# A change to a kernel

A Trainium2 kernel in raw Bass. Each change is traced through the code before it is run; then its result is given, and at the end why.

## The inputs

From the reference program:

~~~python
kernel_name = 'mk_decoder_postln_d1_seqx_r8_f287f1'
~~~

The reference program's inputs, by name, type and shape:

~~~text
x: float32 [32, 64, 128]
ctx_1024: float32 [32, 64, 128]
L0_attn_wq_sem: float32 [128, 64]
L0_attn_wk_sem: float32 [128, 64]
L0_attn_wq_geo: float32 [128, 64]
L0_attn_wk_geo: float32 [128, 64]
L0_attn_wv: float32 [128, 128]
L0_attn_wo: float32 [128, 128]
L0_attn_k_sem_null: float32 [64]
L0_attn_k_geo_null: float32 [64]
L0_attn_v_null: float32 [128]
L0_xattn_Wq: float32 [128, 128]
L0_xattn_bq: float32 [128]
L0_xattn_Wk: float32 [128, 128]
L0_xattn_bk: float32 [128]
L0_xattn_Wv: float32 [128, 128]
L0_xattn_bv: float32 [128]
L0_xattn_Wo: float32 [128, 128]
L0_xattn_bo: float32 [128]
L0_ffn_W1: float32 [8, 128, 512]
L0_ffn_b1: float32 [8, 512]
L0_ffn_W2: float32 [8, 512, 128]
L0_ffn_b2: float32 [8, 128]
L0_ffn_Wr: float32 [128, 8]
L0_ffn_br: float32 [8]
~~~

## The kernel

This version passes the check below. Parts that the changes do not touch are left out, as marked.

~~~python
from contextlib import ExitStack
import numpy as np
import concourse.bass as bass
from concourse import mybir
ALU = mybir.AluOpType
ACT = mybir.ActivationFunctionType
AX = mybir.AxisListType
F32 = mybir.dt.float32
BF16 = mybir.dt.bfloat16
I32 = mybir.dt.int32
U32 = mybir.dt.uint32
P = 128
B, T, D = 32, 64, 128
H, HD = 16, 8
E, F = 8, 512
NT = B * T // P
BPT = P // T
EPS = 1e-5
STRIPS, HPS = 4, 4
FC = F // P
SLOTS = (NT * P + E * (P - 1)) // P
REGION = NT * P + P
ROW = D + 2
NO_TOKEN = 1 << 20
SCALE = 0.5
# ... lines 26 to 33 stand in the diff
for _n, _w in CONSTS:
    COL[_n] = (_at, _at + _w)
    _at += _w
NCONST = _at
FIRST_CONSTS = COL["chan8"][0]
class Tile:
    def __init__(self, c, i=None, U=1):
        self.c, self.i, self.U = c, i, U
        self.n = c if i is None else i * U + c
    def __add__(self, k):
        return Tile(self.c + k, self.i, self.U)
    def ring(self, size):
        return self.c % size
    def turn(self, size):
        return self.c // size if self.i is None else self.i * (self.U // size) + self.c // size
def run_steps(eng, step, total, U, tail):
    looped = (total - tail) // U
    with eng.Fori(0, looped) as i:
        for c in range(U):
            step(Tile(c, i, U), False)
    for n in range(looped * U, total):
        step(Tile(n), True)
def decoder_layer(nc, a, out):
    with ExitStack() as ctx:
        def sb(name, shape, dt=F32):
            return ctx.enter_context(nc.sbuf_tensor(name, shape, dt))
        def sem(name):
            return ctx.enter_context(nc.semaphore(name))
# ... lines 62 to 72 stand in the diff
        x_all, ctxT = sb("x_all", [P, NT, D]), sb("ctxT", [P, B * T])
        pad_row = sb("pad_row", [P, ROW])
        token_ids = sb("token_ids", [P, NT], I32)
        def const(name, parts=P):
            lo, hi = COL[name]
# ... lines 78 to 93 stand in the diff
        stats2 = sb("stats2", [P, NT, 6])
        var_eps, rstd = sb("var_eps", [P, 2, NT]), sb("rstd", [P, 2, NT])
        sumT, sqk = sb("sumT", [P, 2, B]), sb("sqk", [P, 3, B])
# ... lines 97 to 114 left out
        gxT, hid, gel, gelT = sb("gxT", [P, 2, P]), sb("hid", [P, 2, F]), sb("gel", [P, 2, F]), sb("gelT", [P, 2, F])
        z, z_stats, z_mv, z_rstd = sb("z", [P, 2, D]), sb("z_stats", [P, 2, 6]), sb("z_mv", [P, 2, 2]), sb("z_rstd", [P, 2, 2])
        z_out = sb("z_out", [P, RING, D])
# ... lines 118 to 126 stand in the diff
            eps2_ready rstd2_ready x2_ready x2T_done x2T_ready logits_done lg_ready lmax_ready ld_ready lex_ready
            lsum_ready gate_ready eq_ready eqr_ready first_ready onehot_ready ranks_done counts_done slot1 slot2
            slot3 slots_ready cnt_ready row_at_ready empties_in route scattered scattered_last ef_ready e_ready
# ... lines 130 to 134 left out
        def count_first(eng, *values):
            values = [v if isinstance(v, int) else eng.to_reg(v) for v in values]
            eng.wait_ge(S["consts_in"], 16)
            return values if len(values) > 1 else values[0]
# ... lines 139 to 146 left out
        def circulants(engine, g):
            shape = [P, 4, 16, 8]
            engine.tensor_tensor(circ[:, 4 * g:4 * g + 4, :].rearrange("p t (a r) -> p t a r", r=8),
                                 const("band").rearrange("p (a r) -> p a r", r=8).unsqueeze(1).to_broadcast(shape),
                                 w_perm[:, :].rearrange("p (t r) -> p t r", r=8)[:, 4 * g:4 * g + 4, :].unsqueeze(2).to_broadcast(shape),
                                 ALU.mult).then_inc(S["circ_ready" if g == 0 else "circ_rest_ready"], 1)
        def add_empties(eng, experts_here):
            eng.wait_ge(S["cnt_ready"], 1)
# ... lines 155 to 169 stand in the diff
        def _(sp):
            def load_x(t):
                if t.i is not None or t.c >= 4:
                    sp.wait_ge(S["v_done"], t.n - 3)
                sp.dma_start(xT[:, t.ring(4), :], a["xT"][:, bass.ds(t.n * P, P)]).then_inc(x_in[t.ring(4)], 16)
            sp.dma_start(wqk[:, :], a["wqk"]).then_inc(S["wqk_in"], 16)
            load_x(Tile(0))
            sp.dma_start(consts[:, 0:FIRST_CONSTS], a["consts"][:, 0:FIRST_CONSTS]).then_inc(S["consts_in"], 16)
# ... lines 178 to 184 stand in the diff
            sp.dma_start(xattn_w[:, :, :], a["xattn_w"]).then_inc(S["weights_in"], 16)
            sp.dma_start(bo_bc[:, :], a["bo"].partition_broadcast(P)).then_inc(S["weights_in"], 16)
            sp.dma_start(ctxT[:, :], a["ctxT"]).then_inc(S["ctxT_in"], 16)
            sp.dma_start(x_all[:, :, :], a["x"].rearrange("(t p) d -> p t d", p=P)).then_inc(S["x_all_in"], 16)
            sp.dma_start(consts[:, FIRST_CONSTS:], a["consts"][:, FIRST_CONSTS:]).then_inc(S["late_consts_in"], 16)
            sp.dma_start(wr[:, :], a["wr"]).then_inc(S["router_in"], 16)
            sp.dma_start(br_bc[:, :], a["br"].partition_broadcast(P)).then_inc(S["router_in"], 16)
            sp.dma_start(token_ids[:, :], a["token_ids"]).then_inc(S["ids_in"], 16)
            sp.dma_start(pad_row[:, :], a["pad_row"].partition_broadcast(P)).then_inc(S["pad_row_in"], 16)
            sp.wait_ge(S["pad_row_in"], 16)
            sp.dma_start(rows_dram[E * REGION:, :], pad_row[:, :]).then_inc(S["empties_in"], 16)
# ... lines 196 to 198 left out
            sp.dma_start(w1[:, :], a["w1"]).then_inc(S["ffn_in"], 16)
            sp.dma_start(w2[:, :], a["w2"]).then_inc(S["ffn_in"], 16)
            sp.dma_start(b1_bc[:, :], a["b1"].partition_broadcast(P)).then_inc(S["ffn_in"], 16)
            sp.dma_start(b2_bc[:, :], a["b2"].partition_broadcast(P)).then_inc(S["ffn_in"], 16)
            def load_rows(t, static, row=None):
                r = t.ring(RING)
                row = sp.value_load(row_at[0:1, bass.ds(t.n, 1)], min_val=0, max_val=E * REGION) if row is None else row
                if not static or t.c >= RING:
                    sp.wait_ge(S["token_taken"], t.n - (RING - 1))
                sp.dma_start(g_rows[:, r, :], rows_dram[bass.ds(row, P), :]).then_inc(gathered[r], 16)
            add_empties(sp, range(E // 2))
            sp.wait_ge(S["row_at_ready"], 1)
            first_rows = [sp.value_load(row_at[0:1, n:n + 1], min_val=0, max_val=E * REGION) for n in range(RING)]
            sp.wait_ge(S["empties_in"], 16 * (E + 1))
            sp.wait_ge(S["scattered"], 16 * (NT - 4))
            sp.wait_ge(S["scattered_last"], 16 * 4)
# ... lines 215 to 217 left out
            with sp.Fori(0, n0) as i:
                for c in range(RING, 2 * RING):
                    load_rows(Tile(c, i, RING), False)
            for n in range(RING + RING * n0, SLOTS):
                load_rows(Tile(n), True)
# ... lines 223 to 273 stand in the diff
            circulants(nc.gpsimd, 2)
            circulants(nc.gpsimd, 3)
            for g in range(GROUPS - 1):
                inverse_std(1, mv2, g, "agg2_ready", "eps2_ready", "rstd2_ready")
            for g in range(GROUPS):
                if g == 1:
                    inverse_std(1, mv2, GROUPS - 1, "agg2_ready", "eps2_ready", "rstd2_ready")
                pool.wait_ge(S["slots_ready"], g + 1)
                pool.wait_ge(S["gate_ready"], g + 1)
                for t in range(4 * g, 4 * g + 4):
                    pool.indirect_dma_start(out=rows_dram, out_offset=bass.IndirectOffsetOnAxis(ap=slots[:, t:t + 1], axis=0),
                                            in_=rows[:, t, :], in_offset=None, bounds_check=E * REGION - 1,
                                            oob_is_err=False).then_inc(S["scattered" if g < GROUPS - 1 else "scattered_last"], 16)
            def deviation(t):
                r = t.ring(2)
                turn = count_first(pool, t.n + 1)
                pool.wait_ge(S["z_agg"], turn)
                nc.gpsimd.tensor_scalar(z_rstd[:, r, 0:1], z_mv[:, r, 1:2], EPS, None, ALU.add).then_inc(S["z_eps"], 1)
                pool.wait_ge(S["z_eps"], t.n + 1)
                nc.gpsimd.tensor_tensor(z_rstd[:, r, 1:2], z_rstd[:, r, 0:1], const("minus_half")[:, 0:1], ALU.pow).then_inc(S["z_rs"], 1)
            def store(t):
                q = t.ring(RING)
                turn = count_first(pool, t.n + 1)
                pool.wait_ge(S["z_ready"], turn)
# ... lines 298 to 304 left out
            run_steps(pool, finish_tile, SLOTS - 1, RING, 0)
            store(Tile(SLOTS - 1))
            for r in range(RING):
                pool.wait_ge(stored[r], 16 * ((SLOTS - 1 - r) // RING + 1))
        @block.tensor
# ... lines 310 to 317 stand in the diff
                pe.wait_ge(S["rope_done"], t.n + 1)
                if t.i is not None or t.c >= 1:
                    pe.wait_ge(S["v_ready"], t.n)
                nc.tensor.transpose(qkT_ps[:, 0:128], roped[:, r, 0:128], ident)
                nc.tensor.transpose(qkT_ps[:, 128:256], roped[:, r, 128:256], ident)
                for b in range(BPT):
                    for half in range(2):
# ... lines 325 to 376 stand in the diff
                nc.tensor.matmul(ps[:, 6, 0:128], xattn_w[:, 2, :], xattn_w[:, 3, :], start=True, stop=True)
                pe.wait_ge(S["bv_ready"], 1)
                nc.tensor.matmul(ps[:, 6, 128:256], bv_bc[:, :], xattn_w[:, 3, :], start=True, stop=True).then_inc(S["bvo_done"], 1)
            def context(g):
                bank = 6 if g == 1 else 4 + g
                if g == 0:
                    pe.wait_ge(S["ctxT_in"], 16)
                    pe.wait_ge(S["wvo_ready"], 1)
                    pe.wait_ge(S["bvo_ready"], 1)
                nc.tensor.matmul(ps[:, bank, :], ident, bvo[:, :].unsqueeze(1).to_broadcast([P, 4, P]), start=True, stop=False, skip_group_check=True)
                for c in range(4):
                    t = 4 * g + c
                    last = nc.tensor.matmul(ps[:, bank, c * P:(c + 1) * P], ctxT[:, t * P:(t + 1) * P], wvo[:, :],
                                            start=False, stop=True, skip_group_check=True)
                last.then_inc(S["cw_done"], 1)
# ... lines 392 to 394 left out
            pe.wait_ge(S["attn_in"], 16 * 4)
            turn_qk(Tile(0))
# ... lines 397 to 426 stand in the diff
                attn_step(Tile(n), True)
                if n == 0:
                    context(1)
                    pe.wait_ge(S["cw_ready"], 2)
            with pe.Fori(0, (NT - 8) // 4) as i:
                for c in range(4, 8):
                    attn_step(Tile(c, i, 4), False)
            for n in range(NT - 4, NT):
                attn_step(Tile(n), True)
            def sums(g):
                for t in range(4 * g, 4 * g + 4):
                    pe.wait_ge(S["x1_ready"], t + 1)
                    last = nc.tensor.matmul(ps[:, 0, BPT * t:BPT * (t + 1)], y_all[:, t, :], const("batch_ind"), start=True, stop=True)
                last.then_inc(S["sums_ready"], 1)
# ... lines 441 to 452 stand in the diff
            nc.tensor.matmul(ps[:, 2, 0:B], xattn_w[:, 1, :], sumT[:, 0, :], start=True, stop=True)
            nc.tensor.matmul(ps[:, 2, B:2 * B], xattn_w[:, 0, :], sumT[:, 1, :], start=True, stop=True).then_inc(S["sqk_done"], 1)
            pe.wait_ge(S["prod_ready"], 1)
            nc.tensor.matmul(ps[0:B, 3, 0:8], sqk[:, 2, :], const("chan8"), start=True, stop=True).then_inc(S["mean_done"], 1)
            pe.wait_ge(S["wt_ready"], 1)
            nc.tensor.matmul(ps[:, 3, 128:256], const("batch_rows", B), w_tiles[:, :], start=True, stop=True).then_inc(S["wtok_done"], 1)
            context(2)
            for g in range(GROUPS):
# ... lines 461 to 467 left out
                for c in range(4):
                    t = 4 * g + c
                    last = nc.tensor.matmul(ps[:, 4 + g, c * P:(c + 1) * P], circ[:, t, :], cw[:, t, :], start=True, stop=True)
                last.then_inc(S["mix_done"], 1)
            def turn_x2(g):
                for c in range(4):
                    pe.wait_ge(S["x2_ready"], 4 * g + c + 1)
                    last = nc.tensor.transpose(ps[:, 4 + g, c * P:(c + 1) * P], rows[:, 4 * g + c, 0:D], ident)
                last.then_inc(S["x2T_done"], 1)
            def router(g):
                pe.wait_ge(S["x2T_ready"], g + 1)
                for c in range(4):
                    last = nc.tensor.matmul(ps[:, g, c * E:(c + 1) * E], x2T[:, 4 * g + c, :], wr[:, :], start=True, stop=True)
                last.then_inc(S["logits_done"], 1)
            def ranks(g):
# ... lines 483 to 485 left out
                last = nc.tensor.matmul(ranks_ps, tri_b, oh, start=True, stop=False, skip_group_check=True)
                for s in range(1, 4):
                    last = nc.tensor.matmul(ranks_ps[:, E * s:], ones_b, oh[:, 0:E * (4 - s)], start=False, stop=True, skip_group_check=True)
                for t in range(4 * g):
                    last = nc.tensor.matmul(ranks_ps, ones_b, onehot[:, t:t + 1, :].to_broadcast([P, 4, E]),
                                            start=False, stop=True, skip_group_check=True)
                last.then_inc(S["ranks_done"], 1)
# ... lines 493 to 504 left out
            for t in range(NT):
                last = nc.tensor.matmul(ps[:, 0, 0:E], ones_b, onehot[:, t, :], start=(t == 0), stop=(t == NT - 1))
# ... lines 507 to 523 left out
            def turn_hidden(t):
                r = t.ring(2)
                pe.wait_ge(S["gel_ready"], t.n + 1)
                for c in range(FC):
                    last = nc.tensor.transpose(ps[:, 2 + r, c * P:(c + 1) * P], gel[:, r, c * P:(c + 1) * P], ident)
                last.then_inc(S["gelT_done"], 1)
            def down(t, static):
# ... lines 531 to 535 left out
                for c in range(FC):
                    last = nc.tensor.matmul(y_ps(r), gelT[:, r, c * P:(c + 1) * P], w2[:, bass.ds(e * (FC * D) + c * D, D)],
                                            start=(c == 0), stop=(c == FC - 1))
                last.then_inc(S["down_done"], 1)
# ... lines 540 to 567 left out
        def _(act):
            def copy(o, i):
# ... lines 570 to 579 stand in the diff
            def take_qv(t):
                r = t.ring(2)
                act.wait_ge(S["v_done"], t.n + 1)
                copy(qkT[:, r, :], qkT_ps).then_inc(S["qkT_ready"], 1)
                for half in range(2):
                    rows_h = slice(64 * half, 64 * half + 64)
                    dst = v_blocks[rows_h, t.ring(4), :].rearrange("p (g w) -> p g w", w=PAIR)
                    src = v_ps[rows_h, :].rearrange("p (g w) -> p g w", w=2 * HD)
                    last = copy(dst[:, :, half * (HD + 1):half * (HD + 1) + HD], src[:, :, half * HD:half * HD + HD])
                last.then_inc(S["v_ready"], 1)
            def exponent(t, half):
                cols_h = slice(512 * half, 512 * half + 512 + H * half)
                act.wait_ge(used[half], t.n + 1)
                nc.scalar.activation(probs[:, t.ring(2), cols_h], probs[:, t.ring(2), cols_h], ACT.Exp, scale=SCALE).then_inc(exped[half], 1)
            act.wait_ge(S["blocks_zero"], 1)
            def take_group(target, g, bank, done, ready):
                act.wait_ge(S[done], g + 1)
                copy(target[:, 4 * g:4 * g + 4, :].rearrange("p a b -> p (a b)"), ps[:, bank, :]).then_inc(S[ready], 1)
# ... lines 598 to 603 left out
            def attn_step(t, static):
                if not static or t.c >= 2:
                    take_attnT(t + -2)
                take_probsT(t, 0)
                if not static or t.c + 1 < NT:
                    exponent(t + 1, 0)
                take_probsT(t, 1)
                if not static or t.c + 3 < NT:
                    take_qv(t + 3)
                if not static or t.c + 1 < NT:
                    exponent(t + 1, 1)
# ... lines 615 to 645 left out
            def take_rows(t):
                act.wait_ge(S["gxT_done"], t.n + 1)
                copy(gxT[:, t.ring(2), :], ps[:, 4 + t.ring(2), 0:P]).then_inc(S["gxT_ready"], 1)
# ... lines 649 to 652 left out
            def take_hidden(t):
                r = t.ring(2)
                act.wait_ge(S["gelT_done"], t.n + 1)
                copy(gelT[:, r, :], ps[:, 2 + r, :]).then_inc(S["gelT_ready"], 1)
# ... lines 657 to 668 left out
        def _(dve):
# ... lines 670 to 675 left out
            def rope(t):
                r = t.ring(2)
                dve.wait_ge(S["proj_done"], t.n + 1)
                main = proj_ps[:, 0:256].rearrange("p (h c) -> p h c", c=HD)
                ra = roped[:, r, :].rearrange("p (h c) -> p h c", c=HD)
                rb = rope_b[:, r, :].rearrange("p (h c) -> p h c", c=4)
                v.tensor_tensor(ra, main, const("cos8").unsqueeze(1).to_broadcast([P, 2 * H, HD]), ALU.mult)
                for a in (0, 2):
# ... lines 684 to 709 stand in the diff
                                rden[:, r, :].unsqueeze(2).to_broadcast([P, H, HD]), ALU.mult).then_inc(S["attn_ready"], 1)
            def residual(t):
                y = y_all[:, bass.ds(t.n, 1), :].squeeze(1)
                dve.wait_ge(S["wo_done"], t.n + 1)
                v.tensor_tensor(y, wo_ps, x_all[:, bass.ds(t.n, 1), :].squeeze(1), ALU.add).then_inc(S["wo_used"], 1)
            def statistics(t):
                turn = count_first(dve, t.n + 1)
                dve.wait_ge(S["wo_used"], turn)
                v.bn_stats(stats[:, bass.ds(t.n, 1), :].squeeze(1), y_all[:, bass.ds(t.n, 1), :].squeeze(1)).then_inc(S["y_all_ready"], 1)
            v.memset(v_blocks[:, :, :], 0.0).then_inc(S["blocks_clear"], 1)
            dve.wait_ge(S["blocks_clear"], 1)
            for half in range(2):
                ones_at = v_blocks[64 * half:64 * half + 64, :, :].rearrange("p r (g w) -> p (r g) w", w=PAIR)[:, :, half * (HD + 1) + HD]
                last = v.memset(ones_at, 1.0)
            last.then_inc(S["blocks_zero"], 1)
# ... lines 725 to 753 stand in the diff
            v.tensor_copy(tri_b, const("earlier"))
# ... lines 755 to 772 stand in the diff
                for c in range(4, 8):
                    attn_step(Tile(c, i, 4), False)
# ... lines 775 to 778 left out
            def normalized(k, mean_var, source, target, t, done):
                v.tensor_scalar(target, source[:, t, :], mean_var[:, t, 0:1], rstd[:, k, t:t + 1],
                                ALU.subtract, ALU.mult).then_inc(S[done], 1)
            def first_norm(g):
                dve.wait_ge(S["rstd_ready"], g + 1)
                for t in range(4 * g, 4 * g + 4):
                    normalized(0, mv, y_all, y_all[:, t, :], t, "x1_ready")
            for n in range(NT - 4, NT):
                attn_step(Tile(n), True)
                if n < NT - 1:
# ... lines 789 to 796 stand in the diff
                statistics(Tile(n))
            aggregate(stats, mv, GROUPS - 1, "y_all_ready", "agg_ready")
            first_norm(GROUPS - 1)
            dve.wait_ge(S["sums_ready"], GROUPS)
            v.tensor_copy(sumT[:, 1, :], ps[:, 0, 0:B]).then_inc(S["sumT_ready"], 1)
            v.tensor_scalar(cols[:, 1:3], cols[:, 1:3], float(T), None, ALU.mult).then_inc(S["sk_ready"], 1)
            dve.wait_ge(S["sqk_done"], 1)
            dve.wait_ge(S["sk_ready"], 1)
            v.tensor_scalar(sqk[:, 0, :], ps[:, 2, 0:B], cols[:, 2:3], 1.0 / (H * T), ALU.add, ALU.mult).then_inc(S["sq_ready"], 1)
            dve.wait_ge(S["sq_ready"], 1)
            v.scalar_tensor_tensor(sqk[:, 2, :], ps[:, 2, B:2 * B], cols[:, 1:2], sqk[:, 0, :], ALU.add, ALU.mult).then_inc(S["prod_ready"], 1)
            dve.wait_ge(S["mean_done"], 1)
            mean = ps[0:B, 3, 0:8]
            v.tensor_reduce(wcol[:, 0:1], mean, AX.X, ALU.max).then_inc(S["m_max"], 1)
            dve.wait_ge(S["m_max"], 1)
            v.tensor_scalar(wsm[:, 0, :], mean, wcol[:, 0:1], None, ALU.subtract).then_inc(S["m_sub"], 1)
            dve.wait_ge(S["m_exp"], 1)
            v.tensor_reduce(wcol[:, 1:2], wsm[:, 1, :], AX.X, ALU.add).then_inc(S["m_sum"], 1)
# ... lines 815 to 817 left out
            v.tensor_scalar(wsm[:, 2, :], wsm[:, 1, :], wcol[:, 2:3], None, ALU.mult).then_inc(S["w_ready"], 1)
            dve.wait_ge(S["w_ready"], 1)
            v.tensor_tensor(w_tiles[:, :].rearrange("p (t c) -> p t c", c=8), const("batch_tile", B).rearrange("p (t c) -> p t c", c=8),
                            wsm[:, 2, :].unsqueeze(1).to_broadcast([B, NT, 8]), ALU.mult).then_inc(S["wt_ready"], 1)
# ... lines 822 to 824 left out
            def permute(half):
# ... lines 826 to 828 left out
                v.tensor_tensor(taps, w_tok[:, :].rearrange("p (t c) -> p t c", c=8)[:, tiles, :].unsqueeze(2).to_broadcast([P, n, 8, 8]),
                                const("tap_of").rearrange("p (r c) -> p r c", c=8).unsqueeze(1).to_broadcast([P, n, 8, 8]),
                                ALU.mult).then_inc(S["wtaps"], 1)
                dve.wait_ge(S["wtaps"], half + 1)
                v.tensor_reduce(w_perm[:, :].rearrange("p (t r) -> p t r", r=8)[:, tiles, :], taps, AX.X, ALU.add).then_inc(S["wperm_ready"], 1)
# ... lines 834 to 955 left out
            def z_statistics(t, static):
                r = t.ring(2)
                turn = count_first(dve, t.n + 1)
# ... lines 959 to 962 left out
                turn = count_first(dve, t.n + 1)
                dve.wait_ge(S["z_st"], turn)
# ... lines 965 to 984 left out
def shape_constants():
# ... lines 986 to 997 left out
    c["batch_tile"] = (p[:, None] // BPT == p[None] // 8)
    c["tap_of"] = ((p[:, None, None] - np.arange(8)[None, :, None]) % 8 == np.arange(8)[None, None]).reshape(P, 64)
    c["band"] = (p[:, None] // T == p[None] // T) & ((p[:, None] - p[None]) % T < 8)
    c["batch_ind"] = (p[:, None] // T == np.arange(BPT)[None])
    c["rev8"] = np.broadcast_to(8 - np.arange(8)[None], (P, 8))
    c["thresholds"] = np.broadcast_to(P * np.arange(16)[None], (P, 16))
# ... lines 1004 to 1010 stand in the diff
    c["earlier"] = p[:, None] < p[None]
    f32 = np.concatenate([c[n].astype(np.float32) for n, _ in CONSTS], 1)
    ids = (P * np.arange(NT)[None] + p[:, None]).astype(np.int32)
    pad = np.zeros(ROW, np.int32)
    pad[D + 1] = NO_TOKEN
    return f32, ids, pad.view(np.float32)
def kernel(**inputs):
# ... lines 1018 to 1021 left out
    L = "L0_attn_"
    def headed(geo, sem):
        return np.concatenate([geo.reshape(-1, H, 4), sem.reshape(-1, H, 4)], 2).reshape(-1, P)
# ... lines 1025 to 1027 left out
    knull = headed(g[L + "k_geo_null"][None], g[L + "k_sem_null"][None])[0]
    arrays = {
        "consts": f32, "token_ids": ids, "pad_row": pad,
        "x": x, "xT": x.T, "ctxT": g["ctx_1024"].reshape(B * T, D).T,
        "wqk": np.concatenate([headed(g[L + "wq_geo"], g[L + "wq_sem"]), headed(g[L + "wk_geo"], g[L + "wk_sem"])], 1),
# ... lines 1033 to 1047 left out
~~~

## The check

Each version is built for the chip and then run in the instruction-level simulator with its race detector on. The run must end, and the outputs must be finite and agree with the reference within bounds. A version can fail by a data race, a semaphore race, a deadlock, NaN or inf, wrong values, a read of memory that it has not written, or a refusal by the build. The simulator fills memory that was never written with NaN and refuses most reads of bytes that still belong to an earlier tile.

## Change 1, to the kernel above

~~~diff
--- before.py
+++ after.py
@@ -26,8 +26,9 @@
 RING = 6
 GROUPS = NT // 4
 PAIR = 2 * (HD + 1)
+KW = T + 1
 CONSTS = [("ident", 128), ("cos8", 8), ("sin4", 4), ("strip", 4), ("strip_head", 4), ("head16", 16), ("causal", T),
-          ("same_pos", T), ("chan8", 8), ("batch_rows", 128), ("batch_tile", 128), ("tap_of", 64),
+          ("chan8", 8), ("batch_rows", 128), ("batch_tile", 128), ("tap_of", 64),
           ("band", 128), ("batch_ind", 2), ("rev8", 8), ("thresholds", 16), ("upto8", 64), ("region_at", E), ("slot_row", SLOTS),
           ("slot_j", SLOTS), ("minus_half", 16), ("earlier", P)]
 COL, _at = {}, 0
@@ -62,11 +63,11 @@
         rows_dram = nc.dram_tensor("token_rows", (E * REGION + P, ROW), F32, kind="Internal").ap()
         ps = ctx.enter_context(nc.psum_tensor("ps", [P, 8, 512], F32))
         consts = sb("consts", [P, NCONST])
-        cb = sb("cb", [P, 2 * P], BF16)
+        cb = sb("cb", [P, 3 * P + KW], BF16)
         wqk, wv, wo = sb("wqk", [P, 256]), sb("wv", [P, P]), sb("wo", [P, P])
         xattn_w = sb("xattn_w", [P, 4, P])
         cols = sb("cols", [P, 4])
-        vnull_bc, bo_bc = sb("vnull_bc", [16, P]), sb("bo_bc", [P, P])
+        vnull_bc, bo_bc = sb("vnull_bc", [P, P]), sb("bo_bc", [P, P])
         wr, br_bc = sb("wr", [P, E]), sb("br_bc", [P, E])
         w1, w2 = sb("w1", [P, E * F]), sb("w2", [P, E * FC * D])
         b1_bc, b2_bc = sb("b1_bc", [P, E * F]), sb("b2_bc", [P, E * D])
@@ -78,16 +79,17 @@
             return consts[0:parts, lo:hi]
         ident = const("ident")
         tri_b, ones_b = cb[:, 0:P], cb[:, P:2 * P]
-        knull, vnull = sb("knull", [P, H]), sb("vnull", [H, H * (HD + 1)])
+        ident_b, causal_b = cb[:, 2 * P:3 * P], cb[:, 3 * P:3 * P + KW]
+        vnull = sb("vnull", [P, H * (HD + 1)])
         bv_bc, wvo, bvo = sb("bv_bc", [P, P]), sb("wvo", [P, P]), sb("bvo", [P, P])
         xT = sb("xT", [P, 4, P])
         roped, rope_b = sb("roped", [P, 2, 256]), sb("rope_b", [P, 2, 128])
-        qkT, q_strips, k4 = sb("qkT", [P, 2, 2 * P]), sb("q_strips", [P, 2, STRIPS, P]), sb("k4", [P, 2, 2, BPT, HPS, T])
+        qkT, k4 = sb("qkT", [P, 2, 2 * P]), sb("k4", [P, 2, BPT, HPS, KW])
         v_blocks = sb("v_blocks", [P, 4, BPT * 8 * PAIR])
-        null_s = sb("null_s", [P, 2, H])
-        row_max, row_max2 = sb("row_max", [P, 2, H]), sb("row_max2", [P, 2, H])
+        row_max = sb("row_max", [P, 2, H])
         probs = sb("probs", [P, 2, H * T + H])
-        probsT, nullT = sb("probsT", [P, 2, 8, P]), sb("nullT", [16, 2, P])
+        probsT = sb("probsT", [P, 2, 8, P])
+        null_v, weighed = sb("null_v", [P, 2, H * (HD + 1)]), sb("weighed", [P, 2, H * (HD + 1)])
         rden, attn, attnT = sb("rden", [P, 2, H]), sb("attn", [P, 2, P]), sb("attnT", [P, 2, P])
         y_all, y2_all = sb("y_all", [P, NT, D]), sb("y2_all", [P, NT, D])
         stats, mv, mv2 = sb("stats", [P, NT, 6]), sb("mv", [P, NT, 2]), sb("mv2", [P, NT, 2])
@@ -118,9 +120,8 @@
         S = {name: sem(name) for name in """
             wqk_in consts_in late_consts_in router_in weights_in attn_in x_in0 x_in1 x_in2 x_in3 x_all_in ctxT_in
             ffn_in ids_in pad_row_in mask_ready blocks_clear blocks_zero knull_ready vnull_ready bv_ready
-            wvo_ready bvo_done bvo_ready proj_done rope_b_done rope_done v_done qkT_ready null_taken k4_ready
-            v_ready null_done exp0 exp1 scored0 scored1 used0 used1 max_a0 max_a1 max0 max1 probsT_done0
-            probsT_done1 probsT_ready attn_done attn_r attn_ready attnT_done attnT_ready wo_done wo_used
+            wvo_ready bvo_done bvo_ready proj_done rope_b_done rope_done v_done qkT_ready k4_ready
+            v_ready exp0 exp1 scored used0 used1 max_ready probsT_done probsT_ready null_v_ready attn_done attn_w attn_r attn_ready attnT_done attnT_ready wo_done wo_used
             y_all_ready agg_ready eps_ready rstd_ready x1_ready sums_ready sumT_ready sqk_done sk_ready sq_ready
             prod_ready mean_done m_max m_sub m_exp m_sum m_rec w_ready wt_ready wtok_done wtok_ready wtaps
             wperm_ready cw_done cw_ready circ_ready circ_rest_ready mix_done y2_ready y2_stats agg2_ready
@@ -155,15 +156,13 @@
             for e in experts_here:
                 count = eng.value_load(cnt_i[0:1, e:e + 1], min_val=0, max_val=NT * P)
                 eng.dma_start(rows_dram[bass.ds(count + e * REGION, P), :], pad_row[:, :]).then_inc(S["empties_in"], 16)
-        scored, used, max_a, maxed, exped = ([S[f"{k}{half}"] for half in range(2)] for k in ("scored", "used", "max_a", "max", "exp"))
-        probsT_done = [S["probsT_done0"], S["probsT_done1"]]
+        used, exped = ([S[f"{k}{half}"] for half in range(2)] for k in ("used", "exp"))
         gathered = [S[f"gathered{r}"] for r in range(RING)]
         stored = [S[f"out_st{r}"] for r in range(RING)]
-        scores_ps = [ps[:, half, :].rearrange("p (h k) -> p h k", k=T) for half in range(2)]
-        nullT_ps, wo_ps = ps[0:16, 2, 0:P], ps[:, 2, 128:256]
-        probsT_ps = [ps[:, 4 + half, :] for half in range(2)]
+        strips_ps = ps[:, 0:STRIPS, 0:HPS * KW].rearrange("p s (h k) -> p s h k", k=KW)
+        probsT_ps = ps[:, 4, :]
+        proj_ps, wo_ps = ps[:, 5, 0:256], ps[:, 5, 256:384]
         attn_ps, attnT_ps = ps[:, 6, 0:H * (HD + 1)], ps[:, 6, 256:384]
-        proj_ps, null_ps = ps[:, 3, 0:256], ps[:, 3, 256:256 + H]
         qkT_ps, v_ps = ps[:, 7, 0:256], ps[:, 7, 256:512]
         block = ctx.enter_context(nc.Block())
         @block.sync
@@ -178,7 +177,7 @@
             sp.dma_start(wv[:, :], a["wv"]).then_inc(S["attn_in"], 16)
             load_x(Tile(1))
             sp.dma_start(cols[:, :], a["cols"]).then_inc(S["attn_in"], 16)
-            sp.dma_start(vnull_bc[:, :], a["v_null"].partition_broadcast(16)).then_inc(S["attn_in"], 16)
+            sp.dma_start(vnull_bc[:, :], a["v_null"].partition_broadcast(P)).then_inc(S["attn_in"], 16)
             load_x(Tile(2))
             sp.dma_start(wo[:, :], a["wo"]).then_inc(S["attn_in"], 16)
             load_x(Tile(3))
@@ -223,51 +222,62 @@
         @block.gpsimd
         def _(pool):
             def rope_add(t):
-                turn, blocks = count_first(pool, t.n + 1, t.n * 4)
+                turn, blocks = count_first(pool, t.n + 1, t.n)
                 pool.wait_ge(S["rope_b_done"], turn)
                 if t.i is not None or t.c >= 2:
                     pool.wait_ge(S["k4_ready"], blocks)
                 r = t.ring(2)
                 ra = roped[:, r, :].rearrange("p (h c) -> p h c", c=HD)[:, :, 0:4]
                 nc.gpsimd.tensor_tensor(ra, ra, rope_b[:, r, :].rearrange("p (h c) -> p h c", c=4), ALU.add).then_inc(S["rope_done"], 1)
-            def qk_blocks(t):
+            def k_blocks(t):
                 turn = count_first(pool, t.n + 1)
                 pool.wait_ge(S["qkT_ready"], turn)
-                pool.wait_ge(S["rope_done"], 2 if t.i is None and t.c == 0 else turn)
-                r = t.ring(2)
-                for half in range(2):
-                    rows_h = slice(64 * half, 64 * half + 64)
-                    strips = slice(2 * half, 2 * half + 2)
-                    nc.gpsimd.tensor_tensor(q_strips[rows_h, r, strips, :], qkT[rows_h, r, 0:P].unsqueeze(1).to_broadcast([64, 2, P]),
-                                            const("strip")[rows_h, strips].unsqueeze(2).to_broadcast([64, 2, P]), ALU.mult).then_inc(S["k4_ready"], 1)
-                    src = qkT[rows_h, r, P:2 * P].rearrange("p (b k) -> p b k", b=BPT).unsqueeze(2).to_broadcast([64, BPT, HPS, T])
-                    m = const("strip_head")[rows_h, :].unsqueeze(1).unsqueeze(3).to_broadcast([64, BPT, HPS, T])
-                    nc.gpsimd.tensor_tensor(k4[rows_h, r, half, :, :, :], src, m, ALU.mult).then_inc(S["k4_ready"], 1)
+                r = t.ring(2)
+                src = qkT[:, r, P:2 * P].rearrange("p (b k) -> p b k", b=BPT).unsqueeze(2).to_broadcast([P, BPT, HPS, T])
+                m = const("strip_head").unsqueeze(1).unsqueeze(3).to_broadcast([P, BPT, HPS, T])
+                nc.gpsimd.tensor_tensor(k4[:, r, :, :, 0:T], src, m, ALU.mult).then_inc(S["k4_ready"], 1)
+            def null_values(t):
+                turn, before = count_first(pool, t.n + 1, t.n - 1 if t.i is not None or t.c >= 2 else 0)
+                pool.wait_ge(exped[1], turn)
+                if t.i is not None or t.c >= 2:
+                    pool.wait_ge(S["attn_w"], before)
+                r = t.ring(2)
+                weights = probs[:, r, H * T:H * T + H].unsqueeze(2).to_broadcast([P, H, HD + 1])
+                nc.gpsimd.tensor_tensor(null_v[:, r, :].rearrange("p (h w) -> p h w", w=HD + 1), weights,
+                                        vnull[:, :].rearrange("p (h w) -> p h w", w=HD + 1), ALU.mult).then_inc(S["null_v_ready"], 1)
             rope_add(Tile(0))
             rope_add(Tile(1))
-            pool.wait_ge(S["mask_ready"], 1)
-            qk_blocks(Tile(0))
-            qk_blocks(Tile(1))
+            k_blocks(Tile(0))
+            k_blocks(Tile(1))
             rope_add(Tile(2))
-            qk_blocks(Tile(2))
+            k_blocks(Tile(2))
             rope_add(Tile(3))
+            pool.wait_ge(S["vnull_ready"], 1)
             def attn_step(t, static):
-                qk_blocks(t + 3)
+                null_values(t)
+                if not static or t.c + 3 < NT:
+                    k_blocks(t + 3)
                 if not static or t.c + 4 < NT:
                     rope_add(t + 4)
-            run_steps(pool, attn_step, NT - 3, 4, 1)
+            for n in range(4):
+                attn_step(Tile(n), True)
+            with pool.Fori(0, (NT - 8) // 4) as i:
+                for c in range(4, 8):
+                    attn_step(Tile(c, i, 4), False)
             def inverse_std(k, mean_var, g, ready, eps_done, done):
                 tiles = slice(4 * g, 4 * g + 4)
                 pool.wait_ge(S[ready], 4 * g + 4)
                 nc.gpsimd.tensor_scalar(var_eps[:, k, tiles], mean_var[:, tiles, 1], EPS, None, ALU.add).then_inc(S[eps_done], 1)
                 pool.wait_ge(S[eps_done], g + 1)
                 nc.gpsimd.tensor_tensor(rstd[:, k, tiles], var_eps[:, k, tiles], const("minus_half")[:, tiles], ALU.pow).then_inc(S[done], 1)
-            pool.wait_ge(S["k4_ready"], 4 * NT)
             pool.wait_ge(S["ids_in"], 16)
             nc.gpsimd.tensor_copy(rows[:, :, D + 1:D + 2].bitcast(I32).squeeze(2), token_ids[:, :])
             pool.wait_ge(S["late_consts_in"], 16)
-            for g in range(GROUPS):
-                inverse_std(0, mv, g, "agg_ready", "eps_ready", "rstd_ready")
+            for n in range(NT - 4, NT):
+                attn_step(Tile(n), True)
+                if n >= NT - 3:
+                    inverse_std(0, mv, n - (NT - 3), "agg_ready", "eps_ready", "rstd_ready")
+            inverse_std(0, mv, GROUPS - 1, "agg_ready", "eps_ready", "rstd_ready")
             pool.wait_ge(S["wperm_ready"], 1)
             circulants(nc.gpsimd, 1)
             pool.wait_ge(S["wperm_ready"], 2)
@@ -310,8 +320,8 @@
         def _(pe):
             def project(t):
                 pe.wait_ge(x_in[t.ring(4)], (t.turn(4) + 1) * 16)
-                if t.i is not None or t.c >= 2:
-                    pe.wait_ge(S["null_taken"], 1 if t.i is None and t.c == 2 else t.n - 2)
+                if t.i is not None or t.c >= 1:
+                    pe.wait_ge(S["rope_b_done"], t.n)
                 nc.tensor.matmul(proj_ps, xT[:, t.ring(4), :], wqk[:, :], start=True, stop=True).then_inc(S["proj_done"], 1)
             def turn_qk(t):
                 r = t.ring(2)
@@ -325,52 +335,50 @@
                         last = nc.tensor.matmul(v_ps[64 * half:64 * half + 64, b * P:(b + 1) * P], xT[:, t.ring(4), b * T:(b + 1) * T],
                                                 wv[:, :], start=True, stop=True)
                 last.then_inc(S["v_done"], 1)
-            def scores(t, half):
-                r = t.ring(2)
-                if half == 0:
-                    pe.wait_ge(S["k4_ready"], (t + 1).n * 4)
+            def scores(t):
+                r = t.ring(2)
                 if t.i is not None or t.c >= 1:
-                    pe.wait_ge(used[half], t.n)
-                for s in range(2):
+                    pe.wait_ge(used[0], t.n)
+                    pe.wait_ge(used[1], t.n)
+                for s in range(STRIPS):
+                    nc.tensor.matmul(ps[:, s, 0:HPS * KW], ident_b, causal_b.unsqueeze(1).to_broadcast([P, HPS, KW]),
+                                     start=True, stop=False, skip_group_check=True)
+                pe.wait_ge(S["k4_ready"], (t + 1).n)
+                for s in range(STRIPS):
+                    rows_s = slice(32 * s, 32 * s + 32)
                     for b in range(BPT):
-                        last = nc.tensor.matmul(ps[b * T:(b + 1) * T, half, 256 * s:256 * s + 256],
-                                                q_strips[:, r, 2 * half + s, b * T:(b + 1) * T],
-                                                k4[:, r, half, b, :, :], start=True, stop=True)
-                last.then_inc(scored[half], 1)
-                if half == 0:
-                    pe.wait_ge(S["rope_b_done"], t.n + 3 if t.i is not None else 2 if t.c == 0 else min(t.c + 3, NT))
-                    nc.tensor.matmul(null_ps, qkT[:, r, 0:P], knull[:, :], start=True, stop=True).then_inc(S["null_done"], 1)
+                        last = nc.tensor.matmul(ps[b * T:(b + 1) * T, s, 0:HPS * KW], qkT[rows_s, r, b * T:(b + 1) * T],
+                                                k4[rows_s, r, b, :, :].rearrange("p h k -> p (h k)"),
+                                                start=False, stop=True, skip_group_check=True)
+                last.then_inc(S["scored"], 1)
             def turn_probs(t, half):
                 r = t.ring(2)
                 pe.wait_ge(exped[half], t.n + 1)
-                if half == 0 and (t.i is not None or t.c >= 1):
-                    pe.wait_ge(S["probsT_ready"], t.n)
+                if half == 1 or t.i is not None or t.c >= 1:
+                    pe.wait_ge(S["probsT_ready"], t.n * 2 + half)
                 for c in range(4 * half, 4 * half + 4):
-                    last = nc.tensor.transpose(probsT_ps[half][:, (c % 4) * P:(c % 4 + 1) * P], probs[:, r, c * P:(c + 1) * P], ident)
-                if half == 1:
-                    if t.i is not None or t.c >= 3:
-                        pe.wait_ge(S["wo_used"], t.n - 2)
-                    last = nc.tensor.transpose(nullT_ps, probs[:, r, H * T:H * T + H], ident)
-                last.then_inc(probsT_done[half], 1)
+                    last = nc.tensor.transpose(probsT_ps[:, (c % 4) * P:(c % 4 + 1) * P], probs[:, r, c * P:(c + 1) * P], ident)
+                last.then_inc(S["probsT_done"], 1)
             def mix_values(t):
                 r = t.ring(2)
-                pe.wait_ge(S["probsT_ready"], t.n + 1)
+                pe.wait_ge(S["probsT_ready"], t.n * 2 + 2)
                 pe.wait_ge(S["v_ready"], t.n + 1)
                 if t.i is not None or t.c >= 1:
                     pe.wait_ge(S["attnT_ready"], t.n)
-                nc.tensor.matmul(attn_ps, nullT[:, r, :], vnull[:, :], start=True, stop=False, skip_group_check=True)
                 for c in range(8):
                     for b in range(BPT):
                         at = PAIR * (8 * b + c)
                         last = nc.tensor.matmul(ps[b * T:(b + 1) * T, 6, PAIR * c:PAIR * (c + 1)], probsT[:, r, c, b * T:(b + 1) * T],
-                                                v_blocks[:, t.ring(4), at:at + PAIR], start=False, stop=True, skip_group_check=True)
+                                                v_blocks[:, t.ring(4), at:at + PAIR], start=True, stop=True)
                 last.then_inc(S["attn_done"], 1)
             def turn_attn(t):
                 pe.wait_ge(S["attn_ready"], t.n + 1)
                 nc.tensor.transpose(attnT_ps, attn[:, t.ring(2), :], ident).then_inc(S["attnT_done"], 1)
-            def project_out(t, read):
+            def project_out(t):
                 pe.wait_ge(S["attnT_ready"], t.n + 1)
-                pe.wait_ge(S["probsT_ready"], read.n + 1)
+                if t.i is not None or t.c >= 1:
+                    pe.wait_ge(S["wo_used"], t.n)
+                pe.wait_ge(S["rope_b_done"], (t + 6).n if t.i is not None else min(t.c + 6, NT))
                 nc.tensor.matmul(wo_ps, attnT[:, t.ring(2), :], wo[:, :], start=True, stop=True).then_inc(S["wo_done"], 1)
             def context_weights():
                 pe.wait_ge(S["weights_in"], 32)
@@ -397,30 +405,27 @@
             project(Tile(1))
             context_weights()
             turn_qk(Tile(1))
+            pe.wait_ge(S["mask_ready"], 1)
             pe.wait_ge(S["knull_ready"], 1)
-            scores(Tile(0), 0)
-            scores(Tile(0), 1)
+            scores(Tile(0))
             project(Tile(2))
             context(0)
             turn_qk(Tile(2))
             project(Tile(3))
-            pe.wait_ge(S["vnull_ready"], 1)
             pe.wait_ge(S["cw_ready"], 1)
             def attn_step(t, static):
-                if not static or t.c + 1 < NT:
-                    scores(t + 1, 0)
                 if not static or t.c >= 2:
                     turn_attn(t + -2)
                 turn_probs(t, 0)
                 if not static or t.c + 1 < NT:
-                    scores(t + 1, 1)
+                    scores(t + 1)
                 turn_probs(t, 1)
                 if not static or t.c >= 1:
                     mix_values(t + -1)
                 if not static or t.c + 3 < NT:
                     turn_qk(t + 3)
                 if not static or t.c >= 2:
-                    project_out(t + -2, t)
+                    project_out(t + -2)
                 if not static or t.c + 4 < NT:
                     project(t + 4)
             for n in range(4):
@@ -441,12 +446,10 @@
             pe.wait_ge(S["late_consts_in"], 16)
             turn_attn(Tile(NT - 2))
             mix_values(Tile(NT - 1))
-            pe.wait_ge(S["wo_used"], NT - 2)
-            project_out(Tile(NT - 2), Tile(NT - 1))
+            project_out(Tile(NT - 2))
             sums(0)
             turn_attn(Tile(NT - 1))
-            pe.wait_ge(S["wo_used"], NT - 1)
-            project_out(Tile(NT - 1), Tile(NT - 1))
+            project_out(Tile(NT - 1))
             for g in range(1, GROUPS):
                 sums(g)
             pe.wait_ge(S["sumT_ready"], 1)
@@ -570,10 +573,8 @@
                 return nc.scalar.activation(o, i, ACT.Copy)
             def take_probsT(t, half):
                 r = t.ring(2)
-                act.wait_ge(probsT_done[half], t.n + 1)
-                last = copy(probsT[:, r, 4 * half:4 * half + 4, :].rearrange("p a b -> p (a b)"), probsT_ps[half])
-                if half == 1:
-                    copy(nullT[:, r, :], nullT_ps).then_inc(S["probsT_ready"], 1)
+                act.wait_ge(S["probsT_done"], t.n * 2 + 1 + half)
+                copy(probsT[:, r, 4 * half:4 * half + 4, :].rearrange("p a b -> p (a b)"), probsT_ps).then_inc(S["probsT_ready"], 1)
             def take_attnT(t):
                 act.wait_ge(S["attnT_done"], t.n + 1)
                 copy(attnT[:, t.ring(2), :], attnT_ps).then_inc(S["attnT_ready"], 1)
@@ -684,26 +685,28 @@
                     last = v.tensor_tensor(rb[:, :, a:a + 2], main[:, :, 2 - a:4 - a],
                                            const("sin4")[:, a:a + 2].unsqueeze(1).to_broadcast([P, 2 * H, 2]), ALU.mult)
                 last.then_inc(S["rope_b_done"], 1)
-            def take_null(t):
-                dve.wait_ge(S["null_done"], t.n + 1)
-                v.tensor_copy(null_s[:, t.ring(2), :], null_ps).then_inc(S["null_taken"], 1)
-            def subtract_max(t, half):
-                r = t.ring(2)
-                heads = slice(8 * half, 8 * half + 8)
-                dve.wait_ge(scored[half], t.n + 1)
-                v.tensor_reduce(row_max[:, r, heads], scores_ps[half], AX.X, ALU.max).then_inc(max_a[half], 1)
-                dve.wait_ge(max_a[half], t.n + 1)
-                dve.wait_ge(S["null_taken"], t.n + 1)
-                v.tensor_tensor(row_max2[:, r, heads], row_max[:, r, heads], null_s[:, r, heads], ALU.max).then_inc(maxed[half], 1)
-                dve.wait_ge(maxed[half], t.n + 1)
-                if half == 1:
-                    v.tensor_tensor(probs[:, r, H * T:H * T + H], null_s[:, r, :], row_max2[:, r, :], ALU.subtract)
-                v.tensor_tensor(probs[:, r, 512 * half:512 * half + 512].rearrange("p (h k) -> p h k", k=T), scores_ps[half],
-                                row_max2[:, r, heads].unsqueeze(2).to_broadcast([P, 8, T]), ALU.subtract).then_inc(used[half], 1)
+            def subtract_max(t):
+                r = t.ring(2)
+                dve.wait_ge(S["scored"], t.n + 1)
+                v.tensor_reduce(row_max[:, r, :].rearrange("p (s h) -> p s h", h=HPS), strips_ps, AX.X, ALU.max).then_inc(S["max_ready"], 1)
+                dve.wait_ge(S["max_ready"], t.n + 1)
+                for half in range(2):
+                    if half == 1:
+                        if t.i is not None or t.c >= 2:
+                            dve.wait_ge(S["null_v_ready"], t.n - 1)
+                        v.tensor_tensor(probs[:, r, H * T:H * T + H].rearrange("p (s h) -> p s h", h=HPS), strips_ps[:, :, :, T],
+                                        row_max[:, r, :].rearrange("p (s h) -> p s h", h=HPS), ALU.subtract)
+                    top = row_max[:, r, 8 * half:8 * half + 8].rearrange("p (s h) -> p s h", h=HPS)
+                    v.tensor_tensor(probs[:, r, 512 * half:512 * half + 512].rearrange("p (s h k) -> p s h k", h=HPS, k=T),
+                                    strips_ps[:, 2 * half:2 * half + 2, :, 0:T], top.unsqueeze(3).to_broadcast([P, 2, HPS, T]),
+                                    ALU.subtract).then_inc(used[half], 1)
             def normalize(t):
                 r = t.ring(2)
-                heads = attn_ps.rearrange("p (h w) -> p h w", w=HD + 1)
+                heads = weighed[:, r, :].rearrange("p (h w) -> p h w", w=HD + 1)
                 dve.wait_ge(S["attn_done"], t.n + 1)
+                dve.wait_ge(S["null_v_ready"], t.n + 1)
+                v.tensor_tensor(weighed[:, r, :], attn_ps, null_v[:, r, :], ALU.add).then_inc(S["attn_w"], 1)
+                dve.wait_ge(S["attn_w"], t.n + 1)
                 v.reciprocal(rden[:, r, :], heads[:, :, HD]).then_inc(S["attn_r"], 1)
                 dve.wait_ge(S["attn_r"], t.n + 1)
                 v.tensor_tensor(attn[:, r, :].rearrange("p (h w) -> p h w", w=HD), heads[:, :, 0:HD],
@@ -725,29 +728,24 @@
             dve.wait_ge(S["consts_in"], 16)
             dve.wait_ge(S["wqk_in"], 16)
             rope(Tile(0))
-            for half in range(2):
-                other = slice(64 - 64 * half, 128 - 64 * half)
-                v.tensor_copy(k4[other, :, half, :, :, :].rearrange("p r b h k -> p r (b h) k"),
-                              const("causal")[other, :].unsqueeze(1).unsqueeze(1).to_broadcast([64, 2, BPT * HPS, T]))
-                last = v.tensor_copy(q_strips[other, :, 2 * half:2 * half + 2, :].rearrange("p r s (b k) -> p r (s b) k", k=T),
-                                     const("same_pos")[other, :].unsqueeze(1).unsqueeze(1).to_broadcast([64, 2, 2 * BPT, T]))
-            last.then_inc(S["mask_ready"], 1)
+            v.tensor_copy(ident_b, ident)
+            v.memset(causal_b[:, T:KW], 0.0)
+            v.tensor_copy(causal_b[:, 0:T], const("causal")).then_inc(S["mask_ready"], 1)
             rope(Tile(1))
             dve.wait_ge(S["attn_in"], 64)
-            v.tensor_scalar(knull[:, :], const("head16"), cols[:, 0:1], None, ALU.mult).then_inc(S["knull_ready"], 1)
+            v.tensor_scalar(k4[:, :, :, :, T].rearrange("p r b h -> p (r b) h"), const("strip_head").unsqueeze(1).to_broadcast([P, 2 * BPT, HPS]),
+                            cols[:, 0:1], None, ALU.mult).then_inc(S["knull_ready"], 1)
             vnull_h = vnull[:, :].rearrange("p (h w) -> p h w", w=HD + 1)
-            v.tensor_tensor(vnull_h[:, :, 0:HD], ident[0:H, 0:H].unsqueeze(2).to_broadcast([H, H, HD]),
-                            vnull_bc[:, :].rearrange("p (h w) -> p h w", w=HD), ALU.mult)
-            v.tensor_copy(vnull_h[:, :, HD], ident[0:H, 0:H]).then_inc(S["vnull_ready"], 1)
+            v.memset(vnull_h[:, :, HD], 1.0)
+            v.tensor_copy(vnull_h[:, :, 0:HD], vnull_bc[:, :].rearrange("p (h w) -> p h w", w=HD)).then_inc(S["vnull_ready"], 1)
             v.tensor_scalar(bv_bc[:, :], ident, 0.0, cols[:, 3:4], ALU.mult, ALU.add).then_inc(S["bv_ready"], 1)
             dve.wait_ge(S["weights_in"], 32)
             dve.wait_ge(S["bvo_done"], 1)
             v.tensor_copy(wvo[:, :], ps[:, 6, 0:128]).then_inc(S["wvo_ready"], 1)
             v.tensor_tensor(bvo[:, :], ps[:, 6, 128:256], bo_bc[:, :], ALU.add).then_inc(S["bvo_ready"], 1)
-            take_null(Tile(0))
-            subtract_max(Tile(0), 0)
-            subtract_max(Tile(0), 1)
+            subtract_max(Tile(0))
             rope(Tile(2))
+            rope(Tile(3))
             dve.wait_ge(S["ctxT_in"], 16)
             v.tensor_reduce(sumT[:, 0, :], ctxT[:, :].rearrange("p (b k) -> p b k", k=T), AX.X, ALU.add)
             dve.wait_ge(S["late_consts_in"], 16)
@@ -755,18 +753,15 @@
             v.memset(ones_b, 1.0)
             dve.wait_ge(S["x_all_in"], 16)
             def attn_step(t, static):
-                if not static or t.c + 3 < NT:
-                    rope(t + 3)
-                if not static or t.c >= 3:
-                    residual(t + -3)
                 if not static or t.c + 1 < NT:
-                    take_null(t + 1)
-                    subtract_max(t + 1, 0)
-                    subtract_max(t + 1, 1)
-                if not static or t.c >= 3:
-                    statistics(t + -3)
+                    subtract_max(t + 1)
                 if not static or t.c >= 1:
                     normalize(t + -1)
+                if not static or t.c + 4 < NT:
+                    rope(t + 4)
+                if not static or t.c >= 2:
+                    residual(t + -2)
+                    statistics(t + -2)
             for n in range(4):
                 attn_step(Tile(n), True)
             with dve.Fori(0, (NT - 8) // 4) as i:
@@ -789,8 +784,6 @@
                     aggregate(stats, mv, n - (NT - 4), "y_all_ready", "agg_ready")
                 if n >= NT - 3:
                     first_norm(n - (NT - 3))
-            residual(Tile(NT - 3))
-            statistics(Tile(NT - 3))
             normalize(Tile(NT - 1))
             for n in (NT - 2, NT - 1):
                 residual(Tile(n))
@@ -1004,7 +997,6 @@
     c["region_at"] = np.broadcast_to(REGION * np.arange(E)[None], (P, E))
     c["slot_row"] = np.broadcast_to(P * np.arange(SLOTS)[None], (P, SLOTS))
     c["upto8"] = np.broadcast_to((np.arange(8)[None] <= np.arange(8)[:, None]).reshape(1, 64), (P, 64))
-    c["same_pos"] = p[:, None] % T == np.arange(T)[None]
     c["slot_j"] = np.broadcast_to(np.arange(SLOTS)[None], (P, SLOTS))
     c["minus_half"] = np.full((P, 16), -0.5)
     c["causal"] = np.where(np.arange(T)[None] <= (p % T)[:, None], 0.0, -1e30)
~~~

### Trace

1. Hunks in order.
 - Constants: `KW = T + 1` = 65, and `same_pos` leaves CONSTS and shape_constants.
 - SBUF: cb grows to 3*128+65 = 449 bf16 columns, vnull_bc and vnull get 128 partitions, k4 becomes [P,2,2,4,65], q_strips, knull, null_s, row_max2 and nullT go, and null_v and weighed [P,2,144] come.
 - Semaphores: scored, max_ready, probsT_done merge; null_v_ready and attn_w are new; null_taken and null_done go.
 - PSUM: scores in banks 0-3 (260 columns each), probsT in bank 4 only, proj and wo in bank 5, attn in bank 6, qkT and v in bank 7.
 - Pool: k_blocks replaces qk_blocks, null_values is new, and the loop is split into 4 + Fori + last 4 with inverse_std interleaved.
 - PE: project, scores, turn_probs, mix_values, project_out. ACT: take_probsT. DVE: subtract_max, normalize, masks, attn_step order.

2. Shapes. NT = 16, B = 32, BPT = 2. Each strip matmul writes 4*65 = 260 fp32, 1040 bytes, inside a 2 KiB bank. The mask operand `causal_b.unsqueeze(1).to_broadcast([P, HPS, KW])` is bf16 with ident_b bf16, so the dtypes agree. The fp32 pair qkT/k4 accumulates onto it in PSUM fp32. -1e30 in bf16 is finite; ident rows multiply zeros by finite values. Causal column T is memset 0. The three writes to ident_b and causal_b are disjoint, and only the last increments mask_ready, on the same in-order DVE queue. Is the increment enough for the earlier two? ScalarE/VectorE queues are strict FIFO as the Trainium skill's PSUM page states, and the DRAIN keeps a later DVE op from starting until the earlier one's pipe empties; the last one finishing implies the others.

3. Accumulation. The mask matmul has start=True over 128 partitions and 260 columns of bank s, which clears and then sets those bits. Then for b=0,1 the output is partitions 64b..64b+63 with start=False, so it adds. Each strip has its own bank. The contraction rows are `rows_s` = 32s..32s+32, so qkT and k4 start at the same partition 32s, K=32: row tile (32s, 64b). For s = 3 the start is 96, a legal row group by the skill's tiling section.

4. Row tiles into one bank: the skill warns that two TensorE writes from different row tiles into one bank × quadrant collide. Bank s receives the mask matmul with K=128 and then row tile s only. Different strips go to different banks. The full-array matmul uses all row groups, so the row-tile matmul s conflicts with its row group and MATMULs start and complete in order. The two b values use different column groups and quadrants. Closed.

5. k4's meaning. Contraction over strip s selects 32 channels = 4 heads; `strip_head` (p, 4) picks the head within the strip. k4[p, r, b, h, k] = k[p, b, k]*strip_head[p,h]. Output column h*65+k. Column 64 holds knull: `k4[:, :, :, :, T]` = strip_head * cols[:,0], previously head16 * cols[:,0]. Same per-strip structure. Mask adds 0 there. The causal mask row is indexed by query partition p: ident.T @ causal gives causal[p, k], with p % T query position. Right.

6. knull write AP: `k4[:, :, :, :, T].rearrange("p r b h -> p (r b) h")`: strides r = 520, b = 260, so the merge is uniform. k_blocks writes columns 0:T only, disjoint. Its operand `k4[:, r, :, :, 0:T]` is 4-D [P,2,4,64], as is m. The src broadcast is [P,2,4,64]. Fine. First read of column T: PE waits knull_ready before `scores(Tile(0))`.

7. Who orders k_blocks(t) rewriting k4[r] after scores(t-2)? k_blocks(t) waits qkT_ready ≥ t+1, i.e. ACT copied turn_qk(t). PE issues turn_qk(t+3) in attn_step(t) after scores(t+1), in order; transposes and the v matmuls increment v_done later than scores(t+1). So v_done for t+3 implies scores(t+1) completed. That also covers ACT rewriting qkT[r]. For the prologue: turn_qk(2) follows scores(0). Closed. Does the ACT copy of qkT(t) also need k_blocks(t-2) to have read? scores(t-2) waited k4_ready ≥ t-1. Closed.

8. rope_add(t) waits `k4_ready ≥ t` for t ≥ 2, after k_blocks(t-1), fine. Who orders DVE rope(t) rewriting roped[r] after turn_qk(t-2) read it? proj_done(t): PE issues project(t) after turn_qk(t-1) in attn_step(t-4), where turn_qk(t-1) precedes project(t). Closed. rope_b[r] rewritten by rope(t) must follow rope_add(t-2): turn_qk(t-2) waited rope_done. In the prologue, project(2) follows turn_qk(1) and project(3) follows turn_qk(2). Closed.

9. Bank 5: proj columns 0:256 and wo 256:384. project(t) waits rope_b_done ≥ t, so DVE's read of tile t-1 is finished. But DVE's residual read of wo in bank 5 against PE project writing bank 5? In attn_step(t): project_out(t-2), then project(t+4). DVE order: ... normalize(t-1), rope(t+4), residual(t-2). project(t+4) increments proj_done, which rope(t+4) awaits, and residual comes after rope(t+4), so residual(t-2) runs only after project(t+4) completed. The next PE write of bank 5 is project_out(t-1) in step t+1: waits wo_used ≥ t-1 (tiles 0..t-2 used) and rope_b_done ≥ (t-1)+6 = t+5, so rope(t+4) is done. Then project(t+5) waits rope_b_done ≥ t+5 and is behind project_out. First trips: project(3) waits rope_b 3; project(4) at step 0 waits 4, and DVE has rope(3) before the loop. project(5) at step 1 waits 5: rope(4) in DVE step 0. project_out(0) at step 2 waits min(6,16): rope(5) in DVE step 1. Good. Tail: t=12 (c=12 static): project_out(10) waits 16, rope(15) occurs in step 11. Closed.

10. Deadlock around project_out(t-2) at step t. It needs attnT_ready(t-2), from turn_attn(t-2) at the top of PE step t, from attn_ready(t-2), normalize(t-2) in DVE step t-1, which needs attn_done(t-2): mix_values(t-2) in PE step t-1, before turn_qk. DVE step t-1: subtract_max(t) needs scores(t), issued by PE at step t-1 before. Good. scores(t+1) wait used ≥ t+1 (call n = t+1): subtract_max(t) in DVE step t-1, which precedes normalize(t-2), rope(t+3) [needs project(t+3), PE step t-1 end]. Fine.

11. ACT. take_attnT(t-2), take_probsT(t,0), exponent(t+1,0), take_probsT(t,1), take_qv(t+3), exponent(t+1,1). PE step t: turn_probs(t,0) waits probsT_ready ≥ 2t, scores(t+1), turn_probs(t,1) waits 2t+1. exponent(t+1,0) waits used0 ≥ t+2 from subtract_max(t+1), depending on scores(t+1), issued before turn_probs(t,1). But take_probsT(t,1) waits behind exponent(t+1,0), satisfied. null_values(t) on Pool waits exp1 ≥ t+1. mix_values(t-1) waits probsT_ready ≥ 2t, already met. v_ready of t-1 is earlier. Fine.

12. DVE's added waits: subtract_max(t+1), null_v_ready ≥ t at step t: null_values(t-1) needs exp1 of t-1, and `attn_w ≥ t-2` (normalize(t-3)). Pool step t-1: null_values(t-1), then k_blocks(t+2) needs qkT_ready(t+2), take_qv at ACT step t-1. All earlier. normalize(t-1) needs null_v_ready ≥ t. null_v[r] rewrite: null_values(t) waits attn_w ≥ t-1, so normalize(t-2)'s read finished. For t = 2: 1. Good. probs[:,r,512 part] rewrite by subtract_max(t+1) after PE transposes of t-1: scored(t+1) follows turn_probs(t-1,1) on PE. Closed.

13. Same-engine pair in subtract_max: used[1] is on the last op, the null write on the op before, in-order. exponent half 1 covers 512:1040. half-1 used PE overwrite: covers strips 2,3 and the null columns of all strips, and PE waits both. Bank collision: DVE half 1 reads banks 0-3 while PE waits. ACT reads bank 4; PE writes gated by probsT_ready. Bank 6: mix_values(t) waits attnT_ready ≥ t. Does normalize's read of attn_ps finish? attnT_ready(t-1) follows attn_ready(t-1). turn_attn(t-2) writes bank 6 while DVE reads attn_ps of t-1? mix(t-1) comes later in step t. Closed.

14. Bank 6 at mix start=True: does each clear erase another's data? Only bits are cleared; every matmul is K=128 single, nothing accumulates. turn_attn later overwrites its own columns. Null added by DVE: one PSUM input and one SBUF, legal; Pool's null_values is all SBUF.

15. Context matmuls. context(0) writes bank 4 before the loop and cw_ready 1 is awaited. context(1) uses bank 6 after attn_step(0) and cw_ready 2 is awaited; at n=0 no mix has run. context_weights writes bank 6, read by DVE before wvo_ready and bvo_ready. `context(2)` uses bank 6 (4+2) late, after the attention tail; its readers came earlier. sums write ps[:,0]: bank 0, after subtract_max(15): sums(0) follows mix_values(15), behind probs of 15. Late bank 2, 3 likewise.

16. Tail of Pool: attn_step(13) then inverse_std(0,mv,0), which waits agg_ready 4. DVE: in loop n from 12, `aggregate(..., n-(NT-4), ...)` under `n < NT-1` at n = 12 gives group 0, before first_norm at n ≥ 13. n=13: first_norm(0) waits rstd_ready 1, so Pool must have done attn_step(13). Pool attn_step(13) needs exp1 ≥ 14: subtract_max(13) in DVE step 12. Good. n=14: first_norm(1), Pool attn_step(14), exp1 15, DVE step 13. n=15: first_norm(2) after Pool attn_step(15): exp1 16, from subtract_max(15), DVE step 14. ACT must reach it: exponent(15,1) at ACT step 14, after take_probsT(14,1), needing PE turn_probs(14,1). That PE step has project_out(12) later only. But aggregate(2) at n=14 needs statistics of tiles 8-11: residual(n-2) has reached 12. Good. Aggregate of group 3 follows the tail.

17. DVE tail: residual(t-2) in step 15 does tile 13; then normalize(15), residual 14, 15. PE tail: turn_attn(14), mix_values(15), project_out(14), sums(0), turn_attn(15). mix_values(15) waits attnT_ready ≥ 15, i.e. take_attnT(14), by ACT after the loop (left out lines 615 on; unchanged). project_out(14) waits wo_used 14: residual(13), DVE step 15, which follows first_norm? Only first_norm(0) and first_norm(1), traced in step 16: attn_step(15) precedes aggregate(3), first_norm(2) and first_norm(3). sums(0) needs x1_ready 1-4, from first_norm(0). Closed.

18. Warnings left: Pool's strict-barrier caveat concerns cross-core partitions; null_values and k_blocks are lane-local. The `consts` late boundary FIRST_CONSTS is chan8, still after causal; strip_head is early. Removed waits: rope_done in qk_blocks; k_blocks touches no bytes that rope_add writes, and its operands all start at partition 0.

19. Two DVE quadrant rules: operands all start at partition 0. vnull's memset and copy are disjoint. cb grows by 642 bytes while q_strips (4096) leaves, so space shrinks.

20. Weighing. No fault stands. The riskiest new access is bank 5 shared by project, project_out, rope and residual; `pe.wait_ge(S["rope_b_done"], (t + 6).n ...)` with `wo_used` closes it. Next is the bf16 mask opening an fp32 group, legal on the printed lines. The semaphores max_ready, attn_w and probsT_done each have one incrementing engine in order. The forecast is a pass, with builder handling of 4-D operands and the mixed-dtype group as the remaining doubt.

Verdict before the run: it passes the check (chance of passing: 77 in 100).

### Result

The version passed the check. It also gave the right result on a Trainium2 chip.

## Why change 1 passed

A near version failed with a data race:

~~~text
RaceCondition: Single-core race (core 0)
WRITE(probs) without proper synchronization with prior op READ(probs) which is Pool instruction #13, but this WRITE is only synchronized with Pool instructions through #12.
Prior Instruction I-523 :  PL TensorTensor wait:S[exp1]>=1 out=[dt.float32@null_v_set:[[288, 128], [1, 144]]] in=[dt.float32@probs_set+1024:[[2080, 128], [1, 16], [0, 9]], dt.float32@vnull_set:[[144, 128], [1, 144]]] op=AluOpType.mult  update:S[null_v_ready]++1
[cut]
~~~

From that version to this one:

~~~diff
--- before.py
+++ after.py
@@ -238,5 +238,5 @@
                 nc.gpsimd.tensor_tensor(k4[:, r, :, :, 0:T], src, m, ALU.mult).then_inc(S["k4_ready"], 1)
             def null_values(t):
-                turn, before = count_first(pool, t.n + 1, t.n + -1 if t.i is not None or t.c >= 2 else 0)
+                turn, before = count_first(pool, t.n + 1, t.n - 1 if t.i is not None or t.c >= 2 else 0)
                 pool.wait_ge(exped[1], turn)
                 if t.i is not None or t.c >= 2:
@@ -265,6 +265,4 @@
                 for c in range(4, 8):
                     attn_step(Tile(c, i, 4), False)
-            for n in range(NT - 4, NT):
-                attn_step(Tile(n), True)
             def inverse_std(k, mean_var, g, ready, eps_done, done):
                 tiles = slice(4 * g, 4 * g + 4)
@@ -276,6 +274,9 @@
             nc.gpsimd.tensor_copy(rows[:, :, D + 1:D + 2].bitcast(I32).squeeze(2), token_ids[:, :])
             pool.wait_ge(S["late_consts_in"], 16)
-            for g in range(GROUPS):
-                inverse_std(0, mv, g, "agg_ready", "eps_ready", "rstd_ready")
+            for n in range(NT - 4, NT):
+                attn_step(Tile(n), True)
+                if n >= NT - 3:
+                    inverse_std(0, mv, n - (NT - 3), "agg_ready", "eps_ready", "rstd_ready")
+            inverse_std(0, mv, GROUPS - 1, "agg_ready", "eps_ready", "rstd_ready")
             pool.wait_ge(S["wperm_ready"], 1)
             circulants(nc.gpsimd, 1)
@@ -692,4 +693,6 @@
                 for half in range(2):
                     if half == 1:
+                        if t.i is not None or t.c >= 2:
+                            dve.wait_ge(S["null_v_ready"], t.n - 1)
                         v.tensor_tensor(probs[:, r, H * T:H * T + H].rearrange("p (s h) -> p s h", h=HPS), strips_ps[:, :, :, T],
                                         row_max[:, r, :].rearrange("p (s h) -> p s h", h=HPS), ALU.subtract)
~~~

The easiest break is the rewrite of the null-weight columns of `probs`. Pool's `null_values(t)` reads `probs[:, r, H * T:H * T + H]`, and `subtract_max(t + 2)` on DVE writes the same slot, since the ring has two.

This version orders them with `dve.wait_ge(S["null_v_ready"], t.n - 1)` just before that write. For tile 2 the value is 1, so `null_values(0)` has finished.

The wait is needed because `attn_step(t)` on DVE runs `subtract_max(t + 1)` before `normalize(t + -1)`. The last earlier wait, in `normalize(t-2)`, covers `null_values` only through tile t-2, while the write needs tile t-1. The PE path through `scored` covers `k_blocks`, not the null read.

The near version lacks the wait. Its message names I-523: `wait:S[exp1]>=1`, reading `probs_set+1024` and updating `null_v_ready`, which is `null_values(0)`. The write is synchronized one Pool instruction short, through #12 instead of #13. The writing op is cut off; likely it is the null-column subtraction of `subtract_max(2)`.

That accesses to the same bytes must be ordered comes from the checker's message. The Trainium skill's overview also calls unsynchronized access to the same memory a real hazard. The near version on a chip: not run.

The trace in hindsight. The forecast was right. Step 12 decided it only in part: it tested the `null_v_ready` wait for deadlock but did not say that it guards Pool's read of the null columns, and step 20 ranked bank 5 as riskiest instead.

Step 2, "keeps a later DVE op from starting until the earlier one's pipe empties", is too strong: the VectorE page says a next op that is not held starts earlier, and that the DRAIN is no data-visibility fence.

Step 19, "cb grows by 642 bytes", is false: 449 - 256 = 193 bf16 columns, 386 bytes.

Steps 16 and 17 rested on left-out lines for `aggregate` and the ACT tail. The result settles the doubts about 4-D operands and the mixed-dtype group.

To carry over. When a kernel moves work to another engine that reads a two-slot buffer, check that the next writer of that slot waits for this reader at the exact tile, before the write in its own engine's order, and not in a later step.
